# Relational graph layer: normalised gather, typed matmul, per-type mean onto nodes

A Trainium2 kernel in raw Bass, and a series of changes to it. Each change is traced through the code, then its result is given.

VectorE and TensorE first rank the edges with one-hot matmuls and build per-group tables of gather index, position and key. The main loop takes two batches of `U` = 4 chunks per turn: GpSimd gathers rows of `x` into `xg`, VectorE computes `bn_stats` and `means`, ScalarE centres and evacuates, TensorE transposes and multiplies by `W`, and GpSimd scatters rows to `y_dram`. The same turns also prepare later groups through `rank_in_tile`, `perm_hot`, `high_vals` and `permute`. A last phase reads windows of `y_dram`, weights each row by one over the count of equal keys and adds the sums to `x`. Each engine runs its own instruction stream, and counting semaphores such as `s_st`, `s_mv`, `s_nm`, `s_vala` and `s_perm` order the engines and also dependent instructions of one engine.

## The inputs

The reference program's inputs, by name, type and shape:

~~~text
x: float32 [50000, 256]
src: int32 [50000]
dst: int32 [50000]
edge_type_7: int32 [50000]
L0_gnn_weights: float32 [1792, 256]
~~~

## The kernel

This version passes the check below. Parts that the changes do not touch are left out, as marked.

~~~python
from contextlib import ExitStack
import concourse.bass as bass
from concourse import mybir
ALU = mybir.AluOpType
ACT = mybir.ActivationFunctionType
AX = mybir.AxisListType
F32 = mybir.dt.float32
F16 = mybir.dt.float16
I32 = mybir.dt.int32
P = 128
EPS = 1e-5
U = 4
R = 2 * U
AHEAD = 3
RS = 4
GROUPS = 4
WIN_P, WIN_R = 96, 2
WIN = WIN_P * WIN_R
ROW = 260
SENT = 65535
MASKED = 1024
def gnn_kernel(nc, x, src, dst, etype, weights, out):
    N, D = x.shape
    E = src.shape[0]
    T = weights.shape[0] // D
    KB = D // P
    EP = 125
    TILES = E // EP
    TG = TILES // GROUPS
    CH = (TG * EP + T * (P - 1)) // P
    NCH = GROUPS * CH
    SUP = 4 * P
    NS = -(-N // SUP)
    NB = 4 * NS
    LASTP = (N - (NS - 1) * SUP) // 4
    RB = TG // U
    CB = CH // U
    assert E == EP * TILES and TG % U == 0 and CH % U == 0 and 4 * CH <= 512 and NB <= 512
    assert CB == RB + 1 and CH % R == 0 and (CB - AHEAD - 1) % 2 == 0 and NS % RS == 2 and E < SENT and N < SENT and T <= 8 and LASTP * 4 == N - (NS - 1) * SUP
    y_dram = nc.dram_tensor("y_by_position", (E + WIN, ROW), F32, kind="Internal").ap()
    with ExitStack() as ctx:
        def sb(name, shape, dt):
            return ctx.enter_context(nc.sbuf_tensor(name, shape, dt))
        def pb(name, shape, dt=F32):
            return ctx.enter_context(nc.psum_tensor(name, shape, dt))
        def sem(name):
            return ctx.enter_context(nc.semaphore(name))
# ... lines 48 to 59 left out
        W = sb("W", [P, KB, T, D], F32)
# ... lines 61 to 72 left out
        YW = RS * 4 * WIN_R * ROW
# ... lines 74 to 83 left out
        ctyp_f = sb("ctyp_f", [P, NCH], F32)
        ctyp_i = sb("ctyp_i", [P, NCH], I32)
        bcnt = sb("bcnt", [P, NB], F32)
        bend = sb("bend", [P, NB], F32)
# ... lines 88 to 95 left out
        GW = 512
# ... lines 97 to 205 left out
        CONSTS = 9
        INITS = 10
        KEYS = 4
        LOADS = 80
        TABS = 8
        def schedule(eng, turn):
            NONE = (0, False, False, None, None)
            LONE = (CB - AHEAD - 1) // 2
            def plain(m):
                return [(m, True, True, None, None), (m + 1, True, True, None, None)]
            def seam(g, more):
                q = g * CB + 2 * LONE
                m = g * RB + 2 * RB
                first = (m, False, True, g + 1, None)
                turn(q, [first, (m, True, False, None, g + 1) if more else NONE])
                turn(q + 2, plain(m + 1) if more else [NONE, NONE], tabs=g + 1)
            turn(0, plain(RB + AHEAD), first=True)
            with eng.Fori(1, LONE) as i:
                turn(i * 2, plain(i * 2 + RB + AHEAD))
            with eng.Fori(0, GROUPS - 2) as g:
                seam(g, True)
                with eng.Fori(0, LONE) as i:
                    turn(g * CB + CB + i * 2, plain(g * RB + 2 * RB + AHEAD + i * 2))
            seam(GROUPS - 2, False)
            with eng.Fori(0, CB // 2 - 1) as i:
                turn(i * 2 + (GROUPS - 1) * CB, [NONE, NONE])
            turn(GROUPS * CB - 2, [NONE, NONE], last=True)
        @block.sync
        def _(sp):
# ... lines 235 to 246 left out
            def load(s, j, first, parts=P):
                starts = [sp.value_load(bstart_i[0:1, bass.ds(s * 4 + w, 1)], min_val=0, max_val=E) for w in range(4)]
                if not first:
                    sp.wait_ge(s_fin, s * 4 - 4 * RS + 4)
                sp.dma_start(xs[0:parts, j, :],
                             x[bass.ds(s * SUP, 4 * parts), :].rearrange("(p w) c -> p (w c)", w=4)
                             ).then_inc(s_win[j], 16)
                for w in range(4):
                    sp.dma_start(yw[0:WIN_P, j, w, :],
                                 y_dram[bass.ds(starts[w], WIN), :].rearrange("(p r) c -> p (r c)", r=WIN_R)
                                 ).then_inc(s_win[j], 16)
            for j in range(RS):
# ... lines 259 to 264 left out
        def add_edge(pool, bk, e):
            steps = [0]
            def step(ins):
                steps[0] += 1
                ins.then_inc(s_ostep, 1)
                pool.wait_ge(s_ostep, steps[0])
            pool.dma_start(orow[0:1, :], y_dram[bass.ds(e, 1), :]).then_inc(s_oin, 16)
            pool.dma_start(okey[:, 0:1], y_dram[bass.ds(e, 1), D:D + 1].to_broadcast([P, 1])).then_inc(s_oin, 16)
            pool.wait_ge(s_oin, 32)
            step(pool.tensor_copy(okey_i[:, :], okey[:, 0:1]))
            key = pool.value_load(okey_i[0:1, 0:1], min_val=0, max_val=1023)
            step(pool.tensor_tensor(okey[:, 1:2], okey[:, 0:1], bkey[:, bass.ds(bk, 1)], ALU.add))
            step(pool.tensor_scalar(oeq[:, :], gkey[:, :], okey[:, 1:2], None, ALU.is_equal))
            n = GW
# ... lines 279 to 284 left out
            node = nc.s_assert_within((bk // 4) * SUP + bk % 4 + (key % P) * 4, 0, N - 1)
            pool.dma_start(out[bass.ds(node, 1), :], orow[0:1, 0:D], accum_op=ALU.add).then_inc(s_oout, 16)
            pool.wait_ge(s_oout, 16)
            for s in (s_oin, s_ostep, s_oout):
# ... lines 289 to 291 left out
        def _(pool):
# ... lines 293 to 312 left out
            def gather(k, n, used=False):
                pool.wait_ge(s_start, 1)
                pool.wait_ge(s_gidx, n)
                if used:
                    pool.wait_ge(s_h, done)
                pool.indirect_dma_start(xg[:, k, :], None, x, bass.IndirectOffsetOnAxis(ap=gidx[:, k:k + 1], axis=0),
                                        bounds_check=last_node, oob_is_err=False).then_inc(s_gat[k], 16)
            def scatter(k):
                pool.wait_ge(s_start, 1)
                pool.wait_ge(s_sidx, done)
                pool.wait_ge(s_keys, done)
                pool.wait_ge(s_yb, done)
                pool.indirect_dma_start(y_dram[:, :], bass.IndirectOffsetOnAxis(ap=sidx[:, k:k + 1], axis=0),
                                        yb[:, k, :], None, bounds_check=last_edge, oob_is_err=False
                                        ).then_inc(s_sc[k], 16)
# ... lines 328 to 340 left out
            for k in range(R):
                pool.wait_ge(s_sc[k], 16 * NCH // R)
            most = pool.value_load(big_i[0:1, 0:1], min_val=0, max_val=E)
            with pool.If(most > WIN):
                with pool.Fori(0, NB) as bk:
                    size = pool.value_load(bcnt_i[0:1, bass.ds(bk, 1)], min_val=0, max_val=E)
                    start = pool.value_load(bstart_i[0:1, bass.ds(bk, 1)], min_val=0, max_val=E)
                    end = pool.value_load(bend_i[0:1, bass.ds(bk, 1)], min_val=0, max_val=E)
                    with pool.If(size > WIN):
                        with pool.Fori(start, end) as e:
# ... lines 351 to 356 left out
        def _(v):
# ... lines 358 to 365 left out
            def link(ins):
                steps[0] += 1
                ins.then_inc(s_set, 1)
                v.wait_ge(s_set, steps[0])
            v.wait_ge(s_load, 48)
            S, Dn, Ty = src_i[0:EP, :], dst_i[0:EP, :], typ_i[0:EP, :]
            A, B, C, F = (t[0:EP, :] for t in t_i)
# ... lines 373 to 382 left out
            def count(i, first=False):
                for k in range(U):
                    if not first:
                        v.wait_ge(s_hmm, i * U + k - U + 1)
                    v.tensor_scalar(oh[0:EP, k, 0:NS], iota_b[0:EP, 0:NS], super_f[0:EP, bass.ds(i * U + k, 1)], None,
                                    ALU.is_equal).then_inc(s_hoh, 1)
            count(0, True)
# ... lines 390 to 422 left out
            NTG = T * GROUPS
# ... lines 424 to 451 left out
            link(v.tensor_reduce(ctyp_f[:, :], ctyp_w[:, :, :, :].rearrange("p g c t -> p (g c) t"), AX.X, ALU.add))
            link(v.tensor_scalar(ctyp_i[:, :], ctyp_f[:, :], float(T - 1), None, ALU.min))
            v.wait_ge(s_hrow, 2)
            link(v.tensor_copy(bcnt[:, :].rearrange("p (s w) -> p w s", w=4),
# ... lines 456 to 466 left out
            def rank_hot(n, k, first=False):
                if not first:
                    v.wait_ge(s_run, n - U + 1)
                v.tensor_scalar(oh[0:EP, k, :], iota_b[0:EP, :], bucket_f[0:EP, bass.ds(n, 1)], None,
                                ALU.is_equal).then_inc(s_oh, 1)
            def rank_read(n, k):
                v.wait_ge(s_pre, n + 1)
                v.tensor_tensor_reduce(junk[0:EP, :], oh[0:EP, k, :], pP[0:EP, 0:NB], 1.0, 0.0, ALU.mult, ALU.add,
                                       pos4[0:EP, k:k + 1]).then_inc(s_rank, 1)
            def rank_split(m):
                v.wait_ge(s_rank, m * U + U)
                v.tensor_scalar(pos4_i[0:EP, 0, :], pos4[0:EP, :], -1.0, float(SENT), ALU.mult, ALU.add
                                ).then_inc(s_small, 1)
                v.wait_ge(s_small, m * 5 + 1)
                v.tensor_scalar(pos4_i[0:EP, 1, :], pos4_i[0:EP, 0, :], 2047, None, ALU.bitwise_and
                                ).then_inc(s_small, 1)
                v.tensor_scalar(pos4_i[0:EP, 2, :], pos4_i[0:EP, 0, :], 11, None, ALU.arith_shift_right
                                ).then_inc(s_small, 1)
                v.wait_ge(s_small, m * 5 + 3)
                v.tensor_copy(lows[0:EP, bass.ds(m * U, U), 1], pos4_i[0:EP, 1, :]).then_inc(s_small, 1)
                v.tensor_tensor(highs[0:EP, bass.ds(m * U, U)], highs[0:EP, bass.ds(m * U, U)],
                                pos4_i[0:EP, 2, :], ALU.add).then_inc(s_small, 1)
            def perm_hot(n, k, first):
                if not first:
                    v.wait_ge(s_perm, n - U + 1)
                v.tensor_scalar(ohhi[0:EP, k, :], iota_b[0:EP, 0:CH], slot_hi[0:EP, bass.ds(n, 1)], None,
                                ALU.is_equal).then_inc(s_hi, 1)
                v.tensor_scalar(ohlo[0:EP, k, :], iota_b[0:EP, 0:P], slot_lo[0:EP, bass.ds(n, 1)], None,
                                ALU.is_equal).then_inc(s_lo, 1)
            def perm_vals(n, k, small):
                if k == 0:
                    v.wait_ge(s_small, small)
                v.wait_ge(s_hi, n + 1)
                v.tensor_tensor(vals[0:EP, k, 0:2, :], ohhi[0:EP, k, :].unsqueeze(1).to_broadcast([EP, 2, CH]),
                                lows[0:EP, bass.ds(n, 1), :].rearrange("p a b -> p (a b)")
                                .unsqueeze(2).to_broadcast([EP, 2, CH]), ALU.mult).then_inc(s_val, 1)
            def tables(g):
                v.wait_ge(s_perm, (g + 1) * TG)
                v.tensor_copy(m_i[:, :, :].rearrange("p a c -> p (a c)"), pM[:, 0:4 * CH]).then_inc(s_tab, 1)
                n = g * TABS
                c = bass.ds(g * CH, CH)
                v.wait_ge(s_tab, n + 1)
                v.tensor_copy(key_t[:, c], m_i[:, 3, :]).then_inc(s_tab, 1)
                v.tensor_scalar(m2_i[:, 0, :], m_i[:, 2, :], 5, 11, ALU.arith_shift_right, ALU.logical_shift_left
                                ).then_inc(s_tab, 1)
                v.tensor_scalar(m2_i[:, 1, :], m_i[:, 2, :], 31, 11, ALU.bitwise_and, ALU.logical_shift_left
                                ).then_inc(s_tab, 1)
                v.wait_ge(s_tab, n + 4)
                v.tensor_tensor(m2_i[:, 2, :], m2_i[:, 0, :], m_i[:, 0, :], ALU.bitwise_or).then_inc(s_tab, 1)
                v.tensor_tensor(m2_i[:, 3, :], m2_i[:, 1, :], m_i[:, 1, :], ALU.bitwise_or).then_inc(s_tab, 1)
                v.wait_ge(s_tab, n + 6)
                v.tensor_scalar(dst_t[:, c], m2_i[:, 2, :], SENT, None, ALU.bitwise_xor).then_inc(s_tab, 1)
                v.tensor_scalar(pos_t[:, c], m2_i[:, 3, :], SENT, None, ALU.bitwise_xor).then_inc(s_tab, 1)
            stats_end = v.alloc_register("stats_count")
            v.reg_mov(stats_end, 0)
            def stats(q, k, b):
                j = b % 2 * U + k
                v.wait_ge(s_gat[j], q * (16 // 2) + (16 if b % 2 == 0 else 8))
                v.bn_stats(st[:, j, :], xg[:, j, :]).then_inc(s_st, 1)
            def means(q, b):
                v.reg_add(stats_end, stats_end, U)
                v.wait_ge(s_start, 1)
                v.wait_ge(s_st, stats_end)
                for k in range(U):
                    j = b % 2 * U + k
                    v.bn_aggr(mv[:, j, :], st[:, j, :]).then_inc(s_mv, 1)
                v.wait_ge(s_mv, q * U + U)
                j = b % 2 * U
                v.tensor_scalar(nm[:, j:j + U], mv[:, j:j + U, 0], -1.0, None, ALU.mult).then_inc(s_nm, 1)
            def inverse(q, b):
                v.wait_ge(s_sd, q + 1)
                j = b % 2 * U
                v.reciprocal(rstd[:, j:j + U], sd[:, j:j + U]).then_inc(s_rstd, 1)
            def batch(q, b, m, rank, perm, tab=None, first_rank=False, first_perm=False, last=False):
                if b is not None:
                    inverse(q, b)
                for k in range(U):
                    if b is not None and not (last and (b == 1 or k == U - 1)):
                        if k < U - 1:
                            stats(q + 1, k + 1, b + 1)
                        if k == U - 2:
                            means(q + 1, b + 1)
                        if k == U - 1:
                            stats(q + 2, 0, b)
                    if perm:
                        perm_hot((m - 1) * U + k, k, first_perm)
                    if rank:
                        rank_read(m * U + k, k)
                        rank_hot(m * U + k + 1, (k + 1) % U, first_rank and k + 1 < U)
                    if perm:
                        perm_vals((m - 1) * U + k, k, m * 5)
                if rank:
                    rank_split(m)
                if tab is not None:
                    tables(tab)
            rank_hot(0, 0, True)
            batch(None, None, 0, True, False, first_rank=True)
            batch(None, None, 1, True, True, first_perm=True)
            with v.Fori(2, RB) as m:
                batch(None, None, m, True, True)
            batch(None, None, RB, False, True, tab=0)
            batch(None, None, RB, True, False)
            with v.Fori(1, AHEAD) as i:
                batch(None, None, i + RB, True, True)
            for k in range(U):
                stats(0, k, 0)
            means(0, 0)
            stats(1, 0, 1)
            def turn(q, items, first=False, last=False, tabs=None):
                for b, (m, rank, perm, tab, _) in enumerate(items):
                    batch(q + b, b, m, rank, perm, tab, last=last)
            schedule(v, turn)
            def windows(s, j, waited, first=False):
                q, par = slice(0, WIN_P), j % 2
                v.wait_ge(s_win[j], waited)
                key = yw[q, j, :, :].rearrange("p w (r c) -> p w r c", r=WIN_R)[:, :, :, D]
                b4 = blen[q, bass.ds(s * 4, 4)].unsqueeze(2).to_broadcast([WIN_P, 4, WIN_R])
                r4 = rowidx[q, :].unsqueeze(1).to_broadcast([WIN_P, 4, WIN_R])
                v.tensor_tensor(ge[q, par, :, :], r4, b4, ALU.is_ge).then_inc(s_key, 1)
                v.tensor_copy(key_i[q, par, 0, :, :], key).then_inc(s_key, 1)
                v.wait_ge(s_key, s * KEYS + 2)
                v.scalar_tensor_tensor(keym[q, par, :, :], ge[q, par, :, :], float(MASKED), key, ALU.mult, ALU.max
                                       ).then_inc(s_key, 1)
                v.tensor_scalar(key_i[q, par, 1, :, :], key_i[q, par, 0, :, :], P - 1, None, ALU.bitwise_and
                                ).then_inc(s_key, 1)
                v.wait_ge(s_key, s * KEYS + 4)
                v.scalar_tensor_tensor(local[q, par, :, :], ge[q, par, :, :], float(P), key_i[q, par, 1, :, :],
                                       ALU.mult, ALU.add).then_inc(s_wgt, 1)
            def selections(s, j, first=False):
                q, par = slice(0, WIN_P), j % 2
                v.wait_ge(s_krowh, s + 1)
                v.wait_ge(s_krow, s + 1)
                for w in range(4):
                    for r in range(WIN_R):
                        a = w * WIN_R + r
                        v.tensor_scalar(junkc[q, a, :], krow[q, par, w * WIN:(w + 1) * WIN],
                                        keym[q, par, w, r:r + 1], 0.0, ALU.is_equal, ALU.add,
                                        accum_out=cnt[q, par, a:a + 1]).then_inc(s_cnt, 1)
                v.wait_ge(s_cnt, s * 8 + 8)
                v.reciprocal(wgt[q, par, :], cnt[q, par, :]).then_inc(s_inv, 1)
                v.wait_ge(s_inv, s + 1)
                v.wait_ge(s_wgt, s + 1)
                if not first:
                    v.wait_ge(s_sum, s * 4 - 4)
                for w in range(4):
                    for r in range(WIN_R):
                        a = w * WIN_R + r
                        v.tensor_scalar(sel[q, par, a, :], iota_f[q, :], local[q, par, w, r:r + 1],
                                        wgt[q, par, a:a + 1], ALU.is_equal, ALU.mult).then_inc(s_sel, 1)
            windows(0, 0, LOADS)
            for j in range(RS):
                if j + 1 < RS:
                    windows(j + 1, j + 1, LOADS)
                else:
                    windows(RS, 0, 2 * LOADS)
                selections(j, j, first=j < 2)
            with v.Fori(1, NS // RS) as t:
                for j in range(RS):
                    if j + 1 < RS:
                        windows(t * RS + j + 1, j + 1, t * LOADS + LOADS)
                    else:
                        windows(t * RS + RS, 0, t * LOADS + 2 * LOADS)
                    selections(t * RS + j, j)
            windows(NS - 1, 1, (NS // RS + 1) * LOADS)
            selections(NS - 2, 0)
            selections(NS - 1, 1)
        @block.tensor
        def _(pe):
            def mm(o, a, b, **k):
                return pe.matmul(o, a, b, skip_group_check=True, **k)
            pe.wait_ge(s_const, CONSTS)
            pe.wait_ge(s_init, INITS)
            def count(i, first=False):
                for k in range(U):
                    pe.wait_ge(s_hoh, i * U + k + 1)
                    mm(pP[0:NS, 0:4], oh[0:EP, k, 0:NS],
                       is_sub[0:EP, bass.ds(i * U + k, 1), :].rearrange("p a b -> p (a b)"),
                       start=first and k == 0, stop=True).then_inc(s_hmm, 1)
            count(0, True)
            with pe.Fori(1, TILES // U) as i:
                count(i)
            pe.wait_ge(s_hrow, 1)
            for w in range(4):
                t = mm(pP[:, w * NS:(w + 1) * NS], hist[0:NS, w:w + 1].to_broadcast([NS, P]), identf[0:NS, 0:NS],
                       start=True, stop=True)
            t.then_inc(s_hrow, 1)
            NTG = T * GROUPS
            pe.wait_ge(s_rowcnt, 1)
            mm(pM[:, 0:NTG], beforef[0:EP, :], tot[0:EP, 0, :], start=True, stop=True)
            mm(pM[:, NTG:2 * NTG], onesf[0:EP, 0:P], tot[0:EP, 0, :], start=True, stop=True).then_inc(s_base, 1)
            pe.wait_ge(s_start, 1)
            mm(pP[0:EP, 0:NB], onesf[0:1, 0:EP], bstart[0:1, :], start=True, stop=True)
            def rank_in_tile(n, k):
                pe.wait_ge(s_oh, n + 1)
                mm(pP[0:EP, 0:NB], before16[0:EP, 0:EP], oh[0:EP, k, :], start=False, stop=True).then_inc(s_pre, 1)
            def rank_rest(n, k):
                pe.wait_ge(s_rank, n + 1)
                mm(pP[0:EP, 0:NB], notbefore16[0:EP, 0:EP], oh[0:EP, k, :], start=False, stop=True
                   ).then_inc(s_run, 1)
            def permute(n, k):
                pe.wait_ge(s_lo, n + 1)
                pe.wait_ge(s_val, n + 1)
                pe.wait_ge(s_vala, n * 2 + 2)
                mm(pM[:, 0:4 * CH], ohlo[0:EP, k, :], vals[0:EP, k, :, :].rearrange("p a c -> p (a c)"),
                   start=False, stop=True).then_inc(s_perm, 1)
            def clear_slots(g=None):
                if g is not None:
                    pe.wait_ge(s_tab, g * TABS + 1)
                mm(pM[:, 0:4 * CH], zeros16[0:EP, 0:P], zeros16[0:EP, 0:4 * CH], start=True, stop=True)
            def transposes(c, j):
                pe.wait_ge(s_h, c + 1)
                for b in range(KB):
                    t = pe.transpose(pT[j % 2][:, b * P:(b + 1) * P], h[:, j % 4, b * P:(b + 1) * P], identf[:, :])
                t.then_inc(s_tp, 1)
            def product(c, j, typ, first):
                pe.wait_ge(s_hT, c + 1)
                if not first:
                    pe.wait_ge(s_yb, c - 1)
                for b in range(KB):
                    t = mm(pY[j % 2][:, 0:D], hT[:, j % 4, b * P:(b + 1) * P],
                           W[:, b, bass.ds(typ, 1), :].rearrange("p a d -> p (a d)"), start=b == 0, stop=b == KB - 1)
                t.then_inc(s_y, 1)
            def prep(m, rank, perm):
                for k in range(U):
                    if rank:
                        rank_in_tile(m * U + k, k)
                        rank_rest(m * U + k, k)
                    if perm:
                        permute((m - 1) * U + k, k)
            prep(0, True, False)
            clear_slots()
            with pe.Fori(1, RB) as m:
                prep(m, True, True)
            prep(RB, False, True)
            prep(RB, True, False)
            clear_slots(0)
            with pe.Fori(1, AHEAD) as i:
                prep(i + RB, True, True)
            pe.wait_ge(s_w, 16 * KB)
            transposes(0, 0)
            def turn(q, items, first=False, last=False, tabs=None):
                types = [pe.value_load(ctyp_i[0:1, bass.ds(q * U + j, 1)], min_val=0, max_val=T - 1)
                         for j in range(R)]
                for b, (m, rank, perm, _, clear) in enumerate(items):
                    for k in range(U):
                        j = b * U + k
                        c = q * U + j
                        if rank:
                            rank_in_tile(m * U + k, k)
                        if not (last and j == R - 1):
                            transposes(c + 1, j + 1)
                        product(c, j, types[j], first and j < 2)
                        if rank:
                            rank_rest(m * U + k, k)
                        if perm:
                            permute((m - 1) * U + k, k)
                    if clear is not None:
                        clear_slots(clear)
            schedule(pe, turn)
            def key_rows(s, j, first=False):
                pe.wait_ge(s_key, s * KEYS + 3)
                if not first:
                    pe.wait_ge(s_krowh, s)
                    pe.wait_ge(s_krow, s)
                for w in range(4):
                    for r in range(WIN_R):
                        o = (w % 2) * WIN + r * WIN_P
                        t = mm(pK[:, w // 2, o:o + WIN_P],
                               keym[0:WIN_P, j % 2, w, r:r + 1].to_broadcast([WIN_P, P]),
                               ident16[0:WIN_P, 0:WIN_P], start=True, stop=True)
                t.then_inc(s_kbc, 1)
            def sums(s, j, first=False, parts=P):
                for w in range(4):
                    if not first:
                        pe.wait_ge(s_fin, s * 4 + w - 3)
                    else:
                        pe.wait_ge(s_win[j], LOADS)
                    mm(pS[w][0:parts, 0:D], identf[0:parts, 0:parts], xs[0:parts, j, w * D:(w + 1) * D],
                       start=True, stop=False)
                    pe.wait_ge(s_sel, s * 8 + w * 2 + 2)
                    for r in range(WIN_R):
                        a = w * WIN_R + r
                        t = mm(pS[w][0:parts, 0:D], sel[0:WIN_P, j % 2, a, 0:parts],
                               yw[0:WIN_P, j, w, r * ROW:r * ROW + D], start=False, stop=r == WIN_R - 1)
                    t.then_inc(s_sum, 1)
            key_rows(0, 0, True)
            for j in range(RS):
                key_rows(j + 1, (j + 1) % RS)
                sums(j, j, first=j < 1)
            with pe.Fori(1, NS // RS) as t:
                for j in range(RS):
                    key_rows(t * RS + j + 1, (j + 1) % RS)
                    sums(t * RS + j, j)
            key_rows(NS - 1, 1)
            sums(NS - 2, 0)
            sums(NS - 1, 1, parts=LASTP)
        @block.scalar
        def _(act):
            act.wait_ge(s_const, CONSTS)
            def high_vals(n, k, small):
                if k == 0:
                    act.wait_ge(s_small, small)
                act.wait_ge(s_hi, n + 1)
                for a, t in ((2, highs), (3, keys)):
                    act.activation(vals[0:EP, k, a, :], ohhi[0:EP, k, :], ACT.Copy,
                                   scale=t[0:EP, bass.ds(n, 1)]).then_inc(s_vala, 1)
            def gather_index(c, j):
                act.activation(gidx[:, j:j + 1], dst_t[:, bass.ds(c, 1)], ACT.Copy).then_inc(s_gidx, 1)
            def scatter_index(c, j):
                act.activation(sidx[:, j:j + 1], pos_t[:, bass.ds(c, 1)], ACT.Copy).then_inc(s_sidx, 1)
                act.activation(yb[:, j, D:D + 1], key_t[:, bass.ds(c, 1)], ACT.Copy).then_inc(s_keys, 1)
            def deviation(q, b):
                act.wait_ge(s_mv, q * U + U)
                j = b % 2 * U
                act.activation(sd[:, j:j + U], mv[:, j:j + U, 1], ACT.Sqrt, bias=epsc[:, :]).then_inc(s_sd, 1)
            def centre(c, j, q):
                act.wait_ge(s_nm, q + 1)
                j = j % R
                act.activation(h[:, j % 4, :], xg[:, j, :], ACT.Relu, bias=nm[:, j:j + 1]).then_inc(s_h, 1)
            def transposed(c, j):
                act.wait_ge(s_tp, c + 1)
                act.activation(hT[:, j % 4, :], pT[j % 2][:, 0:D], ACT.Copy).then_inc(s_hT, 1)
            def evacuate(c, j, q):
                act.wait_ge(s_y, c + 1)
                act.wait_ge(s_rstd, q + 1)
                act.activation(yb[:, j, 0:D], pY[j % 2][:, 0:D], ACT.Copy, scale=rstd[:, j:j + 1]).then_inc(s_yb, 1)
            def prep(m):
                for k in range(U):
                    high_vals((m - 1) * U + k, k, m * 5)
            with act.Fori(1, RB + 1) as m:
                prep(m)
            act.wait_ge(s_tab, TABS)
            for j in range(R):
                gather_index(j, j)
            with act.Fori(1, AHEAD) as i:
                prep(i + RB)
            deviation(0, 0)
            centre(0, 0, 0)
            centre(1, 1, 0)
            transposed(0, 0)
            def turn(q, items, first=False, last=False, tabs=None):
                if tabs is not None:
                    act.wait_ge(s_tab, tabs * TABS + TABS)
                for b, (m, _, perm, _, _) in enumerate(items):
                    for k in range(U):
                        j = b * U + k
                        c = q * U + j
                        if not last:
                            act.wait_ge(s_gat[j], q * 8 + 16)
                            gather_index(c + R, j)
                        if not first:
                            act.wait_ge(s_sc[j], q * 8)
                        scatter_index(c, j)
                        if perm:
                            high_vals((m - 1) * U + k, k, m * 5)
                        if not (last and j + 2 >= R):
                            if (j + 2) % U == 0:
                                deviation(q + (j + 2) // U, (j + 2) // U)
                            centre(c + 2, j + 2, q + (j + 2) // U)
                        if not (last and j + 1 >= R):
                            transposed(c + 1, j + 1)
                        evacuate(c, j, q + b)
            schedule(act, turn)
            def key_row(s, j, first=False):
                act.wait_ge(s_kbc, s + 1)
                if not first:
                    act.wait_ge(s_cnt, s * 8 - 8)
                for a in range(2):
                    t = act.activation(krow[0:WIN_P, j % 2, a * 2 * WIN:(a + 1) * 2 * WIN],
                                       pK[0:WIN_P, a, 0:2 * WIN], ACT.Copy)
                    t.then_inc(s_krowh, 1) if a == 0 else t.then_inc(s_krow, 1)
            def finish(s, j, stores, parts=P):
                for w in range(4):
                    act.wait_ge(s_sum, s * 4 + w + 1)
                    if w == 0 and stores is not None:
                        act.wait_ge(s_out[j % 2], stores)
                    act.activation(ob[0:parts, j % 2, w * D:(w + 1) * D], pS[w][0:parts, 0:D], ACT.Copy
                                   ).then_inc(s_fin, 1)
                act.wait_ge(s_fin, s * 4 + 4)
                act.dma_start(out[bass.ds(s * SUP, 4 * parts), :].rearrange("(p w) c -> p (w c)", w=4),
                              ob[0:parts, j % 2, :]).then_inc(s_out[j % 2], 16)
            key_row(0, 0, True)
            for j in range(RS):
                key_row(j + 1, (j + 1) % RS, first=j < 1)
                finish(j, j, None if j < 2 else 16)
            with act.Fori(1, NS // RS) as t:
                for j in range(RS):
                    key_row(t * RS + j + 1, (j + 1) % RS)
                    finish(t * RS + j, j, t * 32 + j // 2 * 16)
            key_row(NS - 1, 1)
            finish(NS - 2, 0, NS // RS * 32)
            finish(NS - 1, 1, NS // RS * 32, LASTP)
            for n in range(2):
                act.wait_ge(s_out[n], 16 * NS // 2)
_INS = ["x", "src", "dst", "edge_type_7", "L0_gnn_weights"]
def kernel(**inputs):
    import numpy as _np
    import concourse.bacc as _bacc
    from concourse import mybir as _mybir
    from concourse.bass_utils import run_bass_kernel_spmd as _run
    nc = _bacc.Bacc("TRN2", target_bir_lowering=False, num_devices=1)
    arrays, args = {}, []
    for name in _INS:
        a = _np.ascontiguousarray(inputs[name])
        arrays[f"in_{name}_dram"] = a
        args.append(nc.dram_tensor(f"in_{name}_dram", a.shape, _mybir.dt.from_np(a.dtype), kind="ExternalInput").ap())
    shape = inputs["x"].shape
    args.append(nc.dram_tensor("out_0_dram", shape, _mybir.dt.float32, kind="ExternalOutput").ap())
    gnn_kernel(nc, *args)
    r = _run(nc, [arrays], core_ids=[0])
    return r.results[0]["out_0_dram"]
~~~

## The check

Each version is built for the chip and then run in the instruction-level simulator with its race detector on. The run must end, and the outputs must be finite and agree with the reference within bounds. A version can fail by a data race (a PSUM bank conflict among them), a semaphore race, a deadlock, NaN or inf, wrong values, a read of memory that it has not written, or a refusal by the build. The simulator fills memory that was never written with NaN and refuses most reads of bytes that still belong to an earlier tile.

## Change 1, to the kernel above

~~~diff
--- before.py
+++ after.py
@@ -555,10 +555,14 @@
                         rank_hot(m * U + k + 1, (k + 1) % U, first_rank and k + 1 < U)
                     if perm:
                         perm_vals((m - 1) * U + k, k, m * 5)
+                    if b is not None and not last:
+                        stats(q + 1, k, b + 1)
                 if rank:
                     rank_split(m)
                 if tab is not None:
                     tables(tab)
+                if b is not None and not last:
+                    means(q + 1, b + 1)
             rank_hot(0, 0, True)
             batch(None, None, 0, True, False, first_rank=True)
             batch(None, None, 1, True, True, first_perm=True)
@@ -571,10 +575,9 @@
             for k in range(U):
                 stats(0, k, 0)
             means(0, 0)
-            stats(1, 0, 1)
             def turn(q, items, first=False, last=False, tabs=None):
                 for b, (m, rank, perm, tab, _) in enumerate(items):
-                    batch(q + b, b, m, rank, perm, tab, last=last)
+                    batch(q + b, b, m, rank, perm, tab, last=last and b == 1)
             schedule(v, turn)
             def windows(s, j, waited, first=False):
                 q, par = slice(0, WIN_P), j % 2
@@ -817,12 +820,12 @@
                         if not first:
                             act.wait_ge(s_sc[j], q * 8)
                         scatter_index(c, j)
-                        if perm:
-                            high_vals((m - 1) * U + k, k, m * 5)
                         if not (last and j + 2 >= R):
                             if (j + 2) % U == 0:
                                 deviation(q + (j + 2) // U, (j + 2) // U)
                             centre(c + 2, j + 2, q + (j + 2) // U)
+                        if perm:
+                            high_vals((m - 1) * U + k, k, m * 5)
                         if not (last and j + 1 >= R):
                             transposed(c + 1, j + 1)
                         evacuate(c, j, q + b)
~~~

The change adds a `stats` call to each step of `batch` and a `means` call at its end, drops the prologue's `stats(1, 0, 1)`, narrows `last` to `b == 1`, and moves `high_vals` behind `centre`. Two things are to be checked: whether `s_st`, `s_mv` and `s_nm` advance once per chunk or batch, as their waits assume, and whether `centre` never waits on work that needs the later `high_vals`.

The prologue's four `stats(0, k, 0)` and `means(0, 0)` leave `s_st` and `stats_end` at 4. The calls at the head of each step remain, so turn 0's first batch issues `bn_stats` on slots 5 and 4, then 6 and 5, then 7: increments 5 to 9. `means(1, 1)` at `k == U - 2` sets `stats_end` to 8. That covers slots 4, 5 and 6, but slot 7 is written by the ninth, and `bn_aggr` reads `st[:, 7, :]` with no wait for it. The Trainium skill's page "VectorE: DVE Perf Modes" says the drain does not make such a same-engine read safe.

`s_mv` and `s_nm` also advance twice per batch, a second fault that shows only after this first `means`.

ScalarE's step 2 `deviation`, ahead of `centre`, waits for that same `means`. VectorE reaches it after `rank_read` of step 1, which needs TensorE's `rank_in_tile` of step 1, behind `permute` of step 0. The `high_vals` of step 0 is already issued, so no circle forms there. The unordered read of `st` in turn 0 is a data race.

Verdict: it fails with a data race.

Result: the version failed with a data race.

~~~text
RaceCondition: Single-core race (core 0)
READ(st) without proper synchronization with prior op WRITE(st) which is DVE instruction #1345, but this READ is only synchronized with DVE instructions through #1344.
Prior Instruction I-1853 : DVE BNStats wait:S[s_gat7]>=16 out=[dt.float32@st_set+42:[[48, 128], [1, 6]]] in=[dt.float32@xg_set+1792:[[2048, 128], [1, 256]]]  update:S[s_st]++1
Current Instruction I-1860 : DVE BNStatsAggregate out=[dt.float32@mv_set+14:[[16, 128], [1, 2]]] in=[dt.float32@st_set+42:[[48, 128], [1, 6]]]  update:S[s_mv]++1
~~~

## Change 2, to the kernel above

~~~diff
--- before.py
+++ after.py
@@ -823,6 +823,8 @@
                             if (j + 2) % U == 0:
                                 deviation(q + (j + 2) // U, (j + 2) // U)
                             centre(c + 2, j + 2, q + (j + 2) // U)
+                        if perm:
+                            high_vals((m - 1) * U + k, k, m * 5)
                         if not (last and j + 1 >= R):
                             transposed(c + 1, j + 1)
                         evacuate(c, j, q + b)
~~~

The change adds a call of `high_vals`, under `perm`, after `centre` in the Scalar engine's `turn`. Two things are to be checked: whether `s_vala` reaching `n * 2 + 2` in `permute` implies that both high planes of tile `n` in `vals` are written, and whether every `high_vals` access to `vals` and `ohhi` is ordered against `permute` reading `vals` and `perm_hot` rewriting `ohhi`.

Each `high_vals` call raises `s_vala` by two, and `permute` waits for `n * 2 + 2`. Let n0 be `(RB + AHEAD - 1) * U`, the first tile of turn 0. ScalarE's `prep` calls have covered tiles 0 to n0 - 1, so `s_vala` is 2·n0. Step 0 now calls `high_vals` twice for n0 and reaches 2·n0 + 4, the threshold of `permute` for tile n0 + 1, whose planes 2 and 3 are still old. The count no longer implies the data, on a chip as well.

The first call waits for `s_hi` at n0 + 1, which `perm_hot` raises after `s_perm` has passed n0 - U + 1, so it is ordered behind the earlier `permute`. The second call repeats that wait and the one on `s_small`, both already met. Between the two stands `centre`, whose `s_nm` wait concerns VectorE. The second call's first activation therefore rewrites `vals[0:EP, k, 2, :]` with no wait on the first call's write. `permute` of n0 needs only the first two increments, so it does not wait for it either. The next `perm_hot` on that slot does follow it: the `inverse` ahead of it waits on `s_sd` from `deviation` of step 2, behind the second call.

TensorE reaches tile n0 + 1 only after `transposed(1, 1)`, issued behind this second call, so the unordered write of `vals` comes first: a data race.

Verdict: it fails with a data race.

Result: the version failed with a data race.

~~~text
RaceCondition: Single-core race (core 0)
WRITE(vals) without proper synchronization with prior op WRITE(vals) which is Activation instruction #232, but this WRITE is only synchronized with Activation instructions through #226.
Prior Instruction I-7601 : ACT Activation wait:S[s_hi]>=109 out=[dt.float16@vals_set+208:[[1664, 125], [1, 104]]] in=[dt.float16@ohhi_set:[[416, 125], [1, 104]], 0, dt.float32@highs_set+108:[[400, 125], [1, 1]], 0] func=ActivationFunctionType.Copy  update:S[s_vala]++1
Current Instruction I-7607 : ACT Activation wait:S[s_hi]>=109 out=[dt.float16@vals_set+208:[[1664, 125], [1, 104]]] in=[dt.float16@ohhi_set:[[416, 125], [1, 104]], 0, dt.float32@highs_set+108:[[400, 125], [1, 1]], 0] func=ActivationFunctionType.Copy  update:S[s_vala]++1
~~~

## Change 3, to the kernel above

~~~diff
--- before.py
+++ after.py
@@ -541,13 +541,6 @@
                 if b is not None:
                     inverse(q, b)
                 for k in range(U):
-                    if b is not None and not (last and (b == 1 or k == U - 1)):
-                        if k < U - 1:
-                            stats(q + 1, k + 1, b + 1)
-                        if k == U - 2:
-                            means(q + 1, b + 1)
-                        if k == U - 1:
-                            stats(q + 2, 0, b)
                     if perm:
                         perm_hot((m - 1) * U + k, k, first_perm)
                     if rank:
@@ -555,10 +548,14 @@
                         rank_hot(m * U + k + 1, (k + 1) % U, first_rank and k + 1 < U)
                     if perm:
                         perm_vals((m - 1) * U + k, k, m * 5)
+                    if b is not None and not last:
+                        stats(q + 1, k, b + 1)
                 if rank:
                     rank_split(m)
                 if tab is not None:
                     tables(tab)
+                if b is not None and not last:
+                    means(q + 1, b + 1)
             rank_hot(0, 0, True)
             batch(None, None, 0, True, False, first_rank=True)
             batch(None, None, 1, True, True, first_perm=True)
@@ -571,10 +568,9 @@
             for k in range(U):
                 stats(0, k, 0)
             means(0, 0)
-            stats(1, 0, 1)
             def turn(q, items, first=False, last=False, tabs=None):
                 for b, (m, rank, perm, tab, _) in enumerate(items):
-                    batch(q + b, b, m, rank, perm, tab, last=last)
+                    batch(q + b, b, m, rank, perm, tab, last=last and b == 1)
             schedule(v, turn)
             def windows(s, j, waited, first=False):
                 q, par = slice(0, WIN_P), j % 2
@@ -823,6 +819,8 @@
                             if (j + 2) % U == 0:
                                 deviation(q + (j + 2) // U, (j + 2) // U)
                             centre(c + 2, j + 2, q + (j + 2) // U)
+                        if perm:
+                            high_vals((m - 1) * U + k, k, m * 5)
                         if not (last and j + 1 >= R):
                             transposed(c + 1, j + 1)
                         evacuate(c, j, q + b)
~~~

The change moves `stats` to the end of each `batch` step and `means` behind `tables`, drops `stats(1, 0, 1)`, narrows `last` to `b == 1`, and adds a `high_vals` call after `centre`. Two things are to be checked: whether `tables` can finish its `s_perm` wait before the following `means` has run, and whether `s_vala` at `n * 2 + 2` implies tile `n`'s high planes are written.

In `seam`, `first = (m, False, True, g + 1, None)` makes `tables(g + 1)` wait for `s_perm` at `(g + 2) * TG`, which includes TensorE's `permute` of step 3. In TensorE's order that follows `transposes(c + 1, j + 1)` for slot 4, which waits on `s_h` from `centre` of slot 4. ScalarE reaches that `centre` behind `deviation` of step 2, which waits on `s_mv` from the `means` now placed behind `tables`. VectorE waits for TensorE, TensorE for ScalarE, and ScalarE for VectorE: a closed circle. It lies in the first seam, after turn 0.

Turn 0 already breaks. Its first tile is n0 = `(RB + AHEAD - 1) * U`, and `prep` left `s_vala` at 2·n0. Step 0 calls `high_vals` both before and after `centre`, raising it to 2·n0 + 4, so `permute` of tile n0 + 1 no longer waits for its own high planes.

Earlier still, the second call's waits, on `s_small` at `m * 5` and on `s_hi` at n0 + 1, were already met by the first call. It rewrites `vals[0:EP, k, 2, :]` with nothing on ScalarE waiting for the first call's write of those bytes. That is a data race in step 0, met before any seam.

Verdict: it fails with a data race.

Result: the version failed with a data race.

~~~text
RaceCondition: Single-core race (core 0)
WRITE(vals) without proper synchronization with prior op WRITE(vals) which is Activation instruction #232, but this WRITE is only synchronized with Activation instructions through #226.
Prior Instruction I-7577 : ACT Activation wait:S[s_hi]>=109 out=[dt.float16@vals_set+208:[[1664, 125], [1, 104]]] in=[dt.float16@ohhi_set:[[416, 125], [1, 104]], 0, dt.float32@highs_set+108:[[400, 125], [1, 1]], 0] func=ActivationFunctionType.Copy  update:S[s_vala]++1
Current Instruction I-7583 : ACT Activation wait:S[s_hi]>=109 out=[dt.float16@vals_set+208:[[1664, 125], [1, 104]]] in=[dt.float16@ohhi_set:[[416, 125], [1, 104]], 0, dt.float32@highs_set+108:[[400, 125], [1, 1]], 0] func=ActivationFunctionType.Copy  update:S[s_vala]++1
~~~
